# Raw-engine linear attention plus folded FFN with two post-layernorms: a software-pipelined kernel with hand-placed semaphores over five engines

A Trainium2 kernel in raw Bass, reviewed for correctness before it was run.

## The reference

~~~python
import numpy as np
import jax
import jax.numpy as jnp
def _softmax(x, axis=-1):
    return jax.nn.softmax(x, axis=axis)
def _gelu(x):
    return jax.nn.gelu(x, approximate=True)
def _silu(x):
    return jax.nn.silu(x)
def _sigmoid(x):
    return jax.nn.sigmoid(x)
def _layernorm(x, axis=-1, eps=1e-05):
    m = jnp.mean(x, axis=axis, keepdims=True)
    v = jnp.var(x, axis=axis, keepdims=True)
    return (x - m) / jnp.sqrt(v + eps)
def _scatter_add(tgt, idx, src, axis=0):
    return tgt.at[idx].add(src)
def _segment_sum(src, seg, n):
    return jax.ops.segment_sum(src, seg, n)
kernel_name = 'mk_seq_postln_d1_jaxref_r2_4afa4a'
def setup_inputs(seed: int=0):
    np.random.seed(seed)
    _w = jnp.asarray
    def _L0_attn_setup():
        import jax, jax.numpy as jnp
        import numpy as np
        B, S, DIM, H = (2, 1024, 512, 16)
        D = DIM // H
        def _xavier(key, shape):
            a = float(np.sqrt(6.0 / (shape[0] + shape[1])))
            return jax.random.uniform(key, shape, minval=-a, maxval=a, dtype=jnp.float32)
        def _split_heads(t):
            b, s, _ = t.shape
            return t.reshape(b, s, H, D).transpose(0, 2, 1, 3).reshape(b * H, s, D)
        key = jax.random.key(seed)
        ks = jax.random.split(key, 8)
        x = jax.random.normal(ks[0], (B, S, DIM), dtype=jnp.float32)
        Wq = _xavier(ks[1], (DIM, DIM))
        Wk = _xavier(ks[2], (DIM, DIM))
        Wv = _xavier(ks[3], (DIM, DIM))
        Wo = _xavier(ks[4], (DIM, DIM))
        bq = jax.random.normal(ks[5], (DIM,), dtype=jnp.float32) * 0.02
        bk = jax.random.normal(ks[6], (DIM,), dtype=jnp.float32) * 0.02
        bv = jax.random.normal(ks[7], (DIM,), dtype=jnp.float32) * 0.02
        bo = jnp.zeros((DIM,), dtype=jnp.float32)
        return {'x': x, 'Wq': Wq, 'bq': bq, 'Wk': Wk, 'bk': bk, 'Wv': Wv, 'bv': bv, 'Wo': Wo, 'bo': bo}
    _L0_attn_in = _L0_attn_setup()
    def _L0_ffn_setup():
        import jax, jax.numpy as jnp
        import numpy as np
        D_MODEL = 512
        key = jax.random.key(seed)
        k_x, k_w, k_a1, k_a2 = jax.random.split(key, 4)
        x = jax.random.normal(k_x, (4, 1024, D_MODEL), dtype=jnp.float32)
        weight = jax.random.normal(k_w, (D_MODEL, D_MODEL), dtype=jnp.float32) * 0.02
        aux_weight1 = jax.random.normal(k_a1, (D_MODEL, D_MODEL), dtype=jnp.float32) * 0.02
        aux_weight2 = jax.random.normal(k_a2, (D_MODEL, D_MODEL), dtype=jnp.float32) * 0.02
        bias = jnp.zeros((D_MODEL,), dtype=jnp.float32)
        return {'x': x, 'weight': weight, 'aux_weight1': aux_weight1, 'aux_weight2': aux_weight2, 'bias': bias}
    _L0_ffn_in = _L0_ffn_setup()
    _d = {'L0_attn_x': _L0_attn_in['x'], 'L0_attn_Wq': _L0_attn_in['Wq'], 'L0_attn_bq': _L0_attn_in['bq'], 'L0_attn_Wk': _L0_attn_in['Wk'], 'L0_attn_bk': _L0_attn_in['bk'], 'L0_attn_Wv': _L0_attn_in['Wv'], 'L0_attn_bv': _L0_attn_in['bv'], 'L0_attn_Wo': _L0_attn_in['Wo'], 'L0_attn_bo': _L0_attn_in['bo'], 'L0_ffn_weight': _L0_ffn_in['weight'], 'L0_ffn_aux_weight1': _L0_ffn_in['aux_weight1'], 'L0_ffn_aux_weight2': _L0_ffn_in['aux_weight2'], 'L0_ffn_bias': _L0_ffn_in['bias']}
    _x0 = _d['L0_attn_x']
    _d['L0_attn_x'] = jax.random.normal(jax.random.fold_in(jax.random.key(seed), 1), (8, 2048, 512), dtype=_x0.dtype)
    del _x0
    return _d
def reference(L0_attn_x, L0_attn_Wq, L0_attn_bq, L0_attn_Wk, L0_attn_bk, L0_attn_Wv, L0_attn_bv, L0_attn_Wo, L0_attn_bo, L0_ffn_weight, L0_ffn_aux_weight1, L0_ffn_aux_weight2, L0_ffn_bias):
    def _L0_attn_ref(x, Wq, bq, Wk, bk, Wv, bv, Wo, bo):
        import jax, jax.numpy as jnp
        import numpy as np
        B, S, DIM, H = (2, 1024, 512, 16)
        D = DIM // H
        def _xavier(key, shape):
            a = float(np.sqrt(6.0 / (shape[0] + shape[1])))
            return jax.random.uniform(key, shape, minval=-a, maxval=a, dtype=jnp.float32)
        def _split_heads(t):
            b, s, _ = t.shape
            return t.reshape(b, s, H, D).transpose(0, 2, 1, 3).reshape(b * H, s, D)
        b, s, _ = x.shape
        q = _split_heads(x @ Wq.T + bq)
        k = _split_heads(x @ Wk.T + bk)
        v = _split_heads(x @ Wv.T + bv)
        q = jnp.exp(q)
        k = jnp.exp(k)
        kv = jnp.cumsum(k[:, :, :, None] * v[:, :, None, :], axis=1)
        k1 = jnp.cumsum(k, axis=1)
        num = jnp.einsum('zsD,zsDd->zsd', q, kv)
        den = jnp.sum(q * k1, axis=-1, keepdims=True)
        out = num / den
        out = out.reshape(b, H, s, D).transpose(0, 2, 1, 3).reshape(b, s, DIM)
        return out @ Wo.T + bo
    def _L0_ffn_ref(x, weight, aux_weight1, aux_weight2, bias):
        import jax, jax.numpy as jnp
        import numpy as np
        D_MODEL = 512
        h = jnp.einsum('btc,cd->btd', x, weight)
        h = jnp.einsum('btc,cd->btd', h, aux_weight1)
        h = jnp.einsum('btc,cd->btd', h, aux_weight2)
        return jnp.tanh(h + bias)
    x = L0_attn_x
    x = _layernorm(x + _L0_attn_ref(x, L0_attn_Wq, L0_attn_bq, L0_attn_Wk, L0_attn_bk, L0_attn_Wv, L0_attn_bv, L0_attn_Wo, L0_attn_bo), axis=-1)
    x = _layernorm(x + _L0_ffn_ref(x, L0_ffn_weight, L0_ffn_aux_weight1, L0_ffn_aux_weight2, L0_ffn_bias), axis=-1)
    return x
_drawn_inputs = setup_inputs
def setup_inputs(seed=0):
    import zlib
    import numpy as np
    out = dict(_drawn_inputs(seed))
    spreads = {'L0_attn_bo': (0.0, 0.1), 'L0_ffn_bias': (0.0, 0.1)}
    factors = {'L0_attn_Wq': 3.318, 'L0_attn_bq': 8.0, 'L0_attn_bk': 8.0, 'L0_attn_bv': 2.866}
    for name, (base, spread) in spreads.items():
        noise = np.random.default_rng([zlib.crc32(name.encode()), seed]).standard_normal(out[name].shape)
        drawn = base * np.exp(spread * noise) if base else spread * noise
        out[name] = jnp.asarray(drawn.astype(out[name].dtype))
    for name, factor in factors.items():
        out[name] = (out[name] * factor).astype(out[name].dtype)
    return out
~~~

## The kernel

A first version; none has passed the check yet.

The kernel runs causal linear attention, layernorm, a three-matrix FFN with tanh and a second layernorm over 128 tiles of 128 tokens, keeping a per-batch K·V state and a running key sum on chip. Setup folds the FFN weights into one matrix, folds the V bias and output bias into one broadcast row, and splits the weights into float32r high and low parts for three-pass matmuls. Each slot overlaps stages of different tiles: loads and transposes run eight tiles ahead, Q/K projections four ahead by quad, V one ahead, and FFN and store behind. In the slots, the handoffs between compute engines are semaphores counted in tiles, with register values inside the dynamic loop.

~~~python
import concourse.bass as bass
from concourse import mybir
from contextlib import ExitStack
def linear_attention_ffn_kernel(nc, x, wqT, wkT, wvT, woT, bq, bk, bv, bo, w, a1T, a2, bf, out):
    F32 = mybir.dt.float32
    F32R = mybir.dt.float32r
    ALU = mybir.AluOpType
    ACT = mybir.ActivationFunctionType
    P = 128
    B, S, D = x.shape
    NK = D // P
    HD = 32
    HG = P // HD
    QUAD = 4
    NI = S // P
    NT = NI * B
    EPS = 1e-5
    Q_SHIFT = 8.0
    XIN = 4
    assert B == 2 * QUAD and NI >= 3
    x_t = x.rearrange("b (i p) d -> b i p d", p=P)
    out_t = out.rearrange("b (i p) d -> b i p d", p=P)
    ctx = ExitStack()
    with ctx:
        def sb(name, shape, dt=F32):
            return ctx.enter_context(nc.sbuf_tensor(name, shape, dt))
        def sem(name):
            return ctx.enter_context(nc.semaphore(name))
        WqH, WqL, WkH, WkL, WvH, WvL, WoH, WoL, WfH, WfL = [
            sb(n, [P, NK, D], F32R) for n in
            ("WqH", "WqL", "WkH", "WkL", "WvH", "WvL", "WoH", "WoL", "WfH", "WfL")]
        xin = sb("xin", [P, XIN, D])
        xres = sb("xres", [P, 2, D])
        xTH = sb("xTH", [P, 2, NK, QUAD * P], F32R)
        xTL = sb("xTL", [P, 2, NK, QUAD * P], F32R)
        QT = sb("QT", [P, 2, NK, QUAD * P])
        KT = sb("KT", [P, 2, NK, QUAD * P])
        V = sb("V", [P, 2, D])
        A = sb("A", [P, HG, NK, P])
        Ktok = sb("Ktok", [P, D])
        qk1 = sb("qk1", [P, NK, P])
        o = sb("o", [P, NK, P])
        oH = sb("oH", [P, NK, P], F32R)
        oL = sb("oL", [P, NK, P], F32R)
        r = sb("r", [P, D])
        x1 = sb("x1", [P, 2, D])
        x1H = sb("x1H", [P, NK, P], F32R)
        x1L = sb("x1L", [P, NK, P], F32R)
        z = sb("z", [P, D])
        y = sb("y", [P, 2, D])
        state = sb("state", [P, B, NK, HD])
        k1 = sb("k1", [P, B, NK])
        cbc = sb("cbc", [P, D])
        bfbc = sb("bfbc", [P, D])
        bcol = sb("bcol", [P, 3, NK])
        ident = sb("ident", [P, P])
        blockones = sb("blockones", [P, P])
        ones = sb("ones", [P, P])
        bnst = sb("bnst", [P, 2, 6])
        mv1 = sb("mv1", [P, 2])
        mv2 = sb("mv2", [P, 2])
        ve = sb("ve", [P, 2])
        rstd = sb("rstd", [P, 2])
        mhalf = sb("mhalf", [P, 1])
        SC = ctx.enter_context(nc.psum_tensor("SC", [P, HG, NK * P], F32))
        G = [ctx.enter_context(nc.psum_tensor(f"G{i}", [P, D], F32)) for i in range(4)]
        den_ps, oproj_ps, ktr_ps, qproj_ps = G[0], G[1], G[2], G[3]
        num_ps, x1tr_ps, kproj_ps, state_ps = G[0], G[1], G[2], G[3]
        ffn_ps, v_ps, xtr_ps = G[0], G[1], G[2]
        den_done, scores_done, oproj_done, ktr_done, qproj_done, num_done, x1tr_done, kproj_done, state_done, \
            ffn_done, v_done, xtr_done = [sem(n) for n in (
                "den_done", "scores_done", "oproj_done", "ktr_done", "qproj_done", "num_done", "x1tr_done",
                "kproj_done", "state_done", "ffn_done", "v_done", "xtr_done")]
        scores_out = [sem(f"scores_out{j}") for j in range(HG)]
        ktok_ready, q_ready, k_ready, oh_ready, x1h_ready, tanh_ready, v_ready, xh_ready = [sem(n) for n in (
            "ktok_ready", "q_ready", "k_ready", "oh_ready", "x1h_ready", "tanh_ready", "v_ready", "xh_ready")]
        recip_ready, r_ready, bn1_ready, stats1_ready, x1_ready, o_ready, x1l_ready, state_ready, qk1_ready, \
            z_ready, bn2_ready, stats2_ready, out_ready, xl_ready = [sem(n) for n in (
                "recip_ready", "r_ready", "bn1_ready", "stats1_ready", "x1_ready", "o_ready", "x1l_ready",
                "state_ready", "qk1_ready", "z_ready", "bn2_ready", "stats2_ready", "out_ready", "xl_ready")]
        scan_ready = sem("scan_ready")
        k1_ready = sem("k1_ready")
        masked = sem("masked")
        ve1_ready, rstd1_ready, ve2_ready, rstd2_ready, ol_ready, y_ready, xb_ready = [sem(n) for n in (
            "ve1_ready", "rstd1_ready", "ve2_ready", "rstd2_ready", "ol_ready", "y_ready", "xb_ready")]
        xin_loaded = [sem(f"xin_loaded{i}") for i in range(B)]
        xres_loaded = [sem(f"xres_loaded{i}") for i in range(B)]
        out_stored = [sem(f"out_stored{i}") for i in range(B)]
        small_loaded = sem("small_loaded")
        ffn_w_loaded, wq_loaded, wk_loaded, wv_loaded, wo_loaded = [sem(n) for n in (
            "ffn_w_loaded", "wq_loaded", "wk_loaded", "wv_loaded", "wo_loaded")]
        a12_done, a12_ready, wf_done, c_done = sem("a12_done"), sem("a12_ready"), sem("wf_done"), sem("c_done")
        hi_ready, lo_ready, setup_ready = sem("hi_ready"), sem("lo_ready"), sem("setup_ready")
        ones_zeroed, ident_zeroed, ident_ready, consts_ready, bvrep_ready, bq_ready = [sem(n) for n in (
            "ones_zeroed", "ident_zeroed", "ident_ready", "consts_ready", "bvrep_ready", "bq_ready")]
        a1T_raw, a2_raw = QT[:, 0], QT[:, 1]
        w_raw, wq_raw = KT[:, 0], KT[:, 1]
        wk_raw, wv_raw, wo_raw = QT[:, 0], QT[:, 1], KT[:, 0]
        a12 = A[:, :, :, :].rearrange("p h g q -> p h (g q)")
        bvrep = xres[:, 0, :].rearrange("p (k q) -> p k q", k=NK)
        def wait(engine, semaphore, value):
            if not isinstance(value, int) or value > 0:
                engine.wait_ge(semaphore, value)
        def wait_before(engine, *waits):
            engine.wait_ge(setup_ready, 1)
            for semaphore, value in waits:
                wait(engine, semaphore, value)
        class Chunk:
            def __init__(self, it, engine=None):
                self.it = it
                if engine is not None:
                    self.tiles = {n: engine.compute_val(it * B + n) for n in range(1 - B, 2 * B + 2)}
                    self.loads = {n: engine.compute_val(it * 16 + n * 16) for n in range(0, 3)}
            def count(self, n):
                return min(self.it * B + n, NT) if isinstance(self.it, int) else self.tiles[n]
            def quad_count(self, n):
                return self.count((n // QUAD + 1) * QUAD)
            def dma_count(self, n):
                return (self.it + n // B + 1) * 16 if isinstance(self.it, int) else self.loads[n // B + 1]
            def exists(self, n):
                return not isinstance(self.it, int) or 0 <= B * self.it + n < NT
        def run_slots(engine, slot, ahead, behind):
            for t in range(-ahead, B):
                slot(Chunk(t // B), t % B)
            with engine.Fori(1, NI - 1) as it:
                c = Chunk(it, engine)
                for k in range(B):
                    slot(c, k)
            for t in range(NT - B, NT + behind):
                slot(Chunk(t // B), t % B)
        block = ctx.enter_context(nc.Block())
        @block.sync
        def _(sp):
            def wview(a):
                return a.rearrange("(k p) n -> p k n", p=P)
            sp.dma_start(a1T_raw, wview(a1T)).then_inc(ffn_w_loaded, 16)
            sp.dma_start(a2_raw, wview(a2)).then_inc(ffn_w_loaded, 16)
            sp.dma_start(w_raw, wview(w)).then_inc(ffn_w_loaded, 16)
            sp.dma_start(bcol[:, 0, :], bq).then_inc(small_loaded, 16)
            sp.dma_start(bcol[:, 1, :], bk).then_inc(small_loaded, 16)
            sp.dma_start(bcol[:, 2, :], bv).then_inc(small_loaded, 16)
            sp.dma_start(cbc[:], bo.partition_broadcast(P)).then_inc(small_loaded, 16)
            sp.dma_start(bfbc[:], bf.partition_broadcast(P)).then_inc(small_loaded, 16)
            sp.dma_start(wq_raw, wview(wqT)).then_inc(wq_loaded, 16)
            sp.wait_ge(a12_done, NK)
            sp.dma_start(wk_raw, wview(wkT)).then_inc(wk_loaded, 16)
            sp.dma_start(wv_raw, wview(wvT)).then_inc(wv_loaded, 16)
            sp.wait_ge(wf_done, NK)
            sp.dma_start(wo_raw, wview(woT)).then_inc(wo_loaded, 16)
            def slot(c, k):
                if c.exists(k + 8):
                    wait_before(sp, (xtr_done, c.count(k + 5)))
                    n = k + 8
                    sp.dma_start(xin[:, n % XIN, :], x_t[n % B, c.it + n // B]).then_inc(xin_loaded[n % B], 16)
                if c.exists(k + 1):
                    if isinstance(c.it, int) and c.it * B + k == -1:
                        sp.wait_ge(c_done, 1)
                    wait_before(sp, (r_ready, c.count(k)))
                    n = k + 1
                    sp.dma_start(xres[:, n % 2, :], x_t[n % B, c.it + n // B]).then_inc(xres_loaded[n % B], 16)
                if c.exists(k - 2):
                    wait_before(sp, (out_ready, c.count(k - 1)))
                    n = k - 2
                    sp.dma_start(out_t[n % B, c.it + n // B], y[:, n % 2, :]).then_inc(out_stored[n % B], 16)
            run_slots(sp, slot, 8, 2)
            for n in range(B):
                sp.wait_ge(out_stored[n], 16 * NI)
        @block.tensor
        def _(pe):
            pe.wait_ge(ffn_w_loaded, 48)
            for m in range(NK):
                for k in range(NK):
                    last = nc.tensor.matmul(SC[:, m, :], a1T_raw[:, k, m * P:(m + 1) * P], a2_raw[:, k, :],
                                            start=(k == 0), stop=(k == NK - 1))
                last.then_inc(a12_done, 1)
            for m in range(NK):
                if m == 0:
                    pe.wait_ge(a12_ready, NK)
                for k in range(NK):
                    last = nc.tensor.matmul(G[m][:, :], w_raw[:, k, m * P:(m + 1) * P], a12[:, k, :],
                                            start=(k == 0), stop=(k == NK - 1))
                last.then_inc(wf_done, 1)
            pe.wait_ge(bvrep_ready, NK)
            pe.wait_ge(wo_loaded, 16)
            for k in range(NK):
                last = nc.tensor.matmul(SC[:, 0, :], bvrep[:, k, :], wo_raw[:, k, :],
                                        start=(k == 0), stop=(k == NK - 1))
            last.then_inc(c_done, 1)
            pe.wait_ge(ident_ready, 1)
            pe.wait_ge(consts_ready, 2)
            pe.wait_ge(setup_ready, 1)
            def three_pass(out, statH, statL, movH, movL):
                for k in range(NK):
                    nc.tensor.matmul(out, statH(k), movH(k), start=(k == 0), stop=False)
                    nc.tensor.matmul(out, statH(k), movL(k), start=False, stop=False)
                    last = nc.tensor.matmul(out, statL(k), movH(k), start=False, stop=(k == NK - 1))
                return last
            def slot(c, k):
                b = k % QUAD
                s = (k // QUAD) % 2
                cols = slice(b * P, (b + 1) * P)
                att = c.exists(k)
                ffn = c.exists(k - 1)
                proj = c.exists(k + 4)
                def scores(groups):
                    for g in groups:
                        for j in range(HG):
                            h = slice(j * HD, (j + 1) * HD)
                            last = nc.tensor.matmul(SC[:, j, g * P:(g + 1) * P], KT[h, s, g, cols],
                                                    QT[h, s, g, cols], start=True, stop=True)
                    return last
                if att:
                    wait(pe, qk1_ready, c.count(k + 1))
                    wait(pe, z_ready, c.count(k - 1))
                    nc.tensor.matmul(den_ps[:, :], blockones[:], qk1[:, :, :].rearrange("p g q -> p (g q)"),
                                     start=True, stop=True).then_inc(den_done, 1)
                    wait(pe, k_ready, c.quad_count(k))
                    for j in range(HG):
                        wait(pe, scores_out[j], c.count(k))
                    scores(range(0, NK // 2))
                if ffn:
                    wait(pe, oh_ready, c.count(k))
                    wait(pe, ol_ready, c.count(k))
                    wait(pe, v_ready, c.count(k + 1))
                    three_pass(oproj_ps[:, :], lambda k: oH[:, k, :], lambda k: oL[:, k, :],
                               lambda k: WoH[:, k, :], lambda k: WoL[:, k, :]).then_inc(oproj_done, 1)
                if att:
                    scores(range(NK // 2, NK)).then_inc(scores_done, 1)
                    wait(pe, xl_ready, c.count(k + 8))
                    for g in range(NK):
                        last = nc.tensor.transpose(ktr_ps[:, g * P:(g + 1) * P], KT[:, s, g, cols], ident[:])
                    last.then_inc(ktr_done, 1)
                if proj:
                    ns = 1 - s
                    wait(pe, xl_ready, c.quad_count(k + 4))
                    wait(pe, state_ready, c.count(k))
                    three_pass(qproj_ps[:, :], lambda f: WqH[:, f, b * P:(b + 1) * P],
                               lambda f: WqL[:, f, b * P:(b + 1) * P], lambda f: xTH[:, ns, f, :],
                               lambda f: xTL[:, ns, f, :]).then_inc(qproj_done, 1)
                if att:
                    wait_before(pe, (recip_ready, c.count(k + 1)), (state_ready, c.count(k - 7)))
                    bt = k % B
                    for g in range(NK):
                        for j in range(HG):
                            h = slice(j * HD, (j + 1) * HD)
                            nc.tensor.matmul(num_ps[h, g * P:(g + 1) * P], state[h, bt, g, :], QT[h, s, g, cols],
                                             start=(g == 0), stop=False, skip_group_check=True)
                    wait(pe, v_ready, c.count(k + 1))
                    wait(pe, masked, c.count(k + 1))
                    for g in range(NK):
                        for j in range(HG):
                            h = slice(j * HD, (j + 1) * HD)
                            f0 = g * P + j * HD
                            last = nc.tensor.matmul(num_ps[h, g * P:(g + 1) * P], V[:, k % 2, f0:f0 + HD],
                                                    A[:, j, g, :], start=False, stop=True, skip_group_check=True)
                    last.then_inc(num_done, 1)
                if ffn:
                    wait(pe, x1_ready, c.count(k))
                    wait(pe, r_ready, c.count(k))
                    for g in range(NK):
                        last = nc.tensor.transpose(x1tr_ps[:, g * P:(g + 1) * P],
                                                   x1[:, (k - 1) % 2, g * P:(g + 1) * P], ident[:])
                    last.then_inc(x1tr_done, 1)
                if proj:
                    if att:
                        wait(pe, ktok_ready, c.count(k + 1))
                    else:
                        wait(pe, xl_ready, c.count(k + 8))
                    three_pass(kproj_ps[:, :], lambda f: WkH[:, f, b * P:(b + 1) * P],
                               lambda f: WkL[:, f, b * P:(b + 1) * P], lambda f: xTH[:, ns, f, :],
                               lambda f: xTL[:, ns, f, :]).then_inc(kproj_done, 1)
                if att:
                    wait(pe, ktok_ready, c.count(k + 1))
                    if proj:
                        wait(pe, q_ready, c.count(k + 5))
                    else:
                        wait(pe, state_ready, c.count(k))
                    for g in range(NK):
                        for j in range(HG):
                            f0 = g * P + j * HD
                            last = nc.tensor.matmul(state_ps[j * HD:(j + 1) * HD, g * HD:(g + 1) * HD],
                                                    Ktok[:, f0:f0 + HD], V[:, k % 2, f0:f0 + HD],
                                                    start=True, stop=True)
                    last.then_inc(state_done, 1)
                if ffn:
                    wait(pe, x1h_ready, c.count(k))
                    wait(pe, x1l_ready, c.count(k))
                    wait(pe, o_ready, c.count(k + 1))
                    three_pass(ffn_ps[:, :], lambda f: x1H[:, f, :], lambda f: x1L[:, f, :],
                               lambda f: WfH[:, f, :], lambda f: WfL[:, f, :]).then_inc(ffn_done, 1)
                if c.exists(k + 1):
                    n = k + 1
                    ncols = slice(n % QUAD * P, (n % QUAD + 1) * P)
                    vs = (n // QUAD) % 2
                    wait(pe, x1l_ready, c.count(k))
                    three_pass(v_ps[:, :], lambda f: xTH[:, vs, f, ncols], lambda f: xTL[:, vs, f, ncols],
                               lambda f: WvH[:, f, :], lambda f: WvL[:, f, :]).then_inc(v_done, 1)
                if c.exists(k + 8):
                    n = k + 8
                    wait(pe, xin_loaded[n % B], c.dma_count(n))
                    wait(pe, xl_ready, c.count(k + 8))
                    if proj:
                        wait(pe, k_ready, c.count(k + 5))
                    for g in range(NK):
                        last = nc.tensor.transpose(xtr_ps[:, g * P:(g + 1) * P],
                                                   xin[:, n % XIN, g * P:(g + 1) * P], ident[:])
                    last.then_inc(xtr_done, 1)
            run_slots(pe, slot, 8, 1)
        @block.scalar
        def _(act):
            for m in range(NK):
                act.wait_ge(a12_done, m + 1)
                nc.scalar.activation(a12[:, m, :], SC[:, m, :], ACT.Copy).then_inc(a12_ready, 1)
            for m in range(NK):
                act.wait_ge(wf_done, m + 1)
                nc.scalar.activation(WfH[:, m, :], G[m][:, :], ACT.Copy).then_inc(hi_ready, 1)
            for loaded, hi, raw in ((wq_loaded, WqH, wq_raw), (wk_loaded, WkH, wk_raw),
                                    (wv_loaded, WvH, wv_raw), (wo_loaded, WoH, wo_raw)):
                act.wait_ge(loaded, 16)
                nc.scalar.activation(hi[:, :, :], raw, ACT.Copy).then_inc(hi_ready, 1)
            act.wait_ge(small_loaded, 80)
            act.wait_ge(bq_ready, 1)
            act.wait_ge(setup_ready, 1)
            def slot(c, k):
                b = k % QUAD
                ns = 1 - (k // QUAD) % 2
                att = c.exists(k)
                ffn = c.exists(k - 1)
                proj = c.exists(k + 4)
                if att:
                    wait(act, scores_done, c.count(k + 1))
                    wait(act, num_done, c.count(k))
                    for j in range(HG):
                        nc.scalar.activation(A[:, j, :, :].rearrange("p g q -> p (g q)"), SC[:, j, :],
                                             ACT.Copy).then_inc(scores_out[j], 1)
                    wait(act, ktr_done, c.count(k + 1))
                    wait(act, state_done, c.count(k))
                    nc.scalar.activation(Ktok[:, :], ktr_ps[:, :], ACT.Copy).then_inc(ktok_ready, 1)
                if proj:
                    wait(act, qproj_done, c.count(k + 5))
                    wait(act, num_done, c.quad_count(k - 4))
                    nc.scalar.activation(QT[:, ns, b, :], qproj_ps[:, :], ACT.Exp,
                                         bias=bcol[:, 0, b:b + 1]).then_inc(q_ready, 1)
                if ffn:
                    wait(act, x1tr_done, c.count(k))
                    wait(act, ffn_done, c.count(k - 1))
                    nc.scalar.activation(x1H[:, :, :].rearrange("p g q -> p (g q)"), x1tr_ps[:, :],
                                         ACT.Copy).then_inc(x1h_ready, 1)
                if att:
                    wait(act, o_ready, c.count(k + 1))
                    wait(act, oproj_done, c.count(k))
                    nc.scalar.activation(oH[:, :, :], o[:, :, :], ACT.Copy).then_inc(oh_ready, 1)
                if proj:
                    wait(act, kproj_done, c.count(k + 5))
                    wait(act, num_done, c.quad_count(k - 4))
                    nc.scalar.activation(KT[:, ns, b, :], kproj_ps[:, :], ACT.Exp,
                                         bias=bcol[:, 1, b:b + 1]).then_inc(k_ready, 1)
                if ffn:
                    wait(act, z_ready, c.count(k))
                    nc.scalar.activation(z[:, :], z[:, :], ACT.Tanh).then_inc(tanh_ready, 1)
                if c.exists(k + 1):
                    wait(act, v_done, c.count(k + 2))
                    wait(act, state_done, c.count(k))
                    nc.scalar.activation(V[:, (k + 1) % 2, :], v_ps[:, :], ACT.Copy).then_inc(v_ready, 1)
                if c.exists(k + 8):
                    wait(act, xtr_done, c.count(k + 9))
                    nc.scalar.activation(xTH[:, (k // QUAD) % 2, :, b * P:(b + 1) * P],
                                         xtr_ps[:, :].rearrange("p (g q) -> p g q", g=NK),
                                         ACT.Copy).then_inc(xh_ready, 1)
            run_slots(act, slot, 8, 1)
        @block.vector
        def _(dve):
            for n in range(HG):
                nc.vector.memset(blockones[n * HD:(n + 1) * HD, :], 0.0).then_inc(ones_zeroed, 1)
            dve.wait_ge(ones_zeroed, HG)
            for n in range(HG):
                last = nc.vector.memset(blockones[n * HD:(n + 1) * HD, n * HD:(n + 1) * HD], 1.0)
            last.then_inc(consts_ready, 1)
            nc.vector.memset(state[:, :, :, :], 0.0)
            nc.vector.memset(k1[:, :, :], 0.0)
            nc.vector.memset(ones[:], 1.0)
            nc.vector.memset(bvrep, 1.0).then_inc(consts_ready, 1)
            dve.wait_ge(consts_ready, 2)
            dve.wait_ge(small_loaded, 80)
            nc.vector.tensor_scalar(bcol[:, 0, :], bcol[:, 0, :], -Q_SHIFT, None, ALU.add).then_inc(bq_ready, 1)
            for c in range(NK):
                nc.vector.tensor_scalar(bvrep[:, c, :], bvrep[:, c, :], bcol[:, 2, c:c + 1], None,
                                        ALU.mult).then_inc(bvrep_ready, 1)
            for m in range(NK):
                dve.wait_ge(hi_ready, m + 1)
                nc.vector.tensor_tensor(WfL[:, m, :], G[m][:, :], WfH[:, m, :].bitcast(F32),
                                        ALU.subtract).then_inc(lo_ready, 1)
            for n, (lo, hi, raw) in enumerate(((WqL, WqH, wq_raw), (WkL, WkH, wk_raw), (WvL, WvH, wv_raw),
                                               (WoL, WoH, wo_raw))):
                dve.wait_ge(hi_ready, NK + n + 1)
                nc.vector.tensor_tensor(lo[:, :, :], raw, hi[:, :, :].bitcast(F32),
                                        ALU.subtract).then_inc(lo_ready, 1)
            dve.wait_ge(c_done, 1)
            dve.wait_ge(lo_ready, NK + 4)
            nc.vector.tensor_tensor(cbc[:, :], cbc[:, :], SC[:, 0, :], ALU.add).then_inc(setup_ready, 1)
            def slot(c, k):
                b = k % QUAD
                bt = k % B
                if c.exists(k):
                    wait(dve, den_done, c.count(k + 1))
                    wait(dve, oh_ready, c.count(k))
                    wait(dve, ol_ready, c.count(k))
                    nc.vector.reciprocal(o[:, :, :].rearrange("p g q -> p (g q)"),
                                         den_ps[:, :]).then_inc(recip_ready, 1)
                if c.exists(k - 2):
                    wait(dve, y_ready, c.count(k - 1))
                    nc.vector.bn_stats(bnst[:, 1, :], y[:, k % 2, :]).then_inc(bn2_ready, 1)
                    wait_before(dve, (bn2_ready, c.count(k - 1)), (rstd2_ready, c.count(k - 2)))
                    nc.vector.bn_aggr(mv2[:, :], bnst[:, 1, :]).then_inc(stats2_ready, 1)
                if c.exists(k - 1):
                    wait(dve, oproj_done, c.count(k))
                    wait(dve, xb_ready, c.count(k))
                    wait(dve, x1_ready, c.count(k - 1))
                    nc.vector.tensor_tensor(r[:, :], oproj_ps[:, :], xres[:, (k - 1) % 2, :],
                                            ALU.add).then_inc(r_ready, 1)
                    wait(dve, r_ready, c.count(k))
                    nc.vector.bn_stats(bnst[:, 0, :], r[:, :]).then_inc(bn1_ready, 1)
                    wait_before(dve, (bn1_ready, c.count(k)))
                    nc.vector.bn_aggr(mv1[:, :], bnst[:, 0, :]).then_inc(stats1_ready, 1)
                if c.exists(k - 2):
                    wait(dve, rstd2_ready, c.count(k - 1))
                    wait(dve, stats2_ready, c.count(k - 1))
                    nc.vector.tensor_scalar(y[:, k % 2, :], y[:, k % 2, :], mv2[:, 0:1], rstd[:, 1:2],
                                            ALU.subtract, ALU.mult).then_inc(out_ready, 1)
                if c.exists(k - 1):
                    wait(dve, rstd1_ready, c.count(k))
                    wait(dve, y_ready, c.count(k - 2))
                    nc.vector.tensor_scalar(x1[:, (k - 1) % 2, :], r[:, :], mv1[:, 0:1], rstd[:, 0:1],
                                            ALU.subtract, ALU.mult).then_inc(x1_ready, 1)
                if c.exists(k):
                    wait(dve, num_done, c.count(k + 1))
                    wait(dve, recip_ready, c.count(k + 1))
                    oflat = o[:, :, :].rearrange("p g q -> p (g q)")
                    nc.vector.tensor_tensor(oflat, num_ps[:, :], oflat, ALU.mult).then_inc(o_ready, 1)
                if c.exists(k - 1):
                    wait(dve, x1h_ready, c.count(k))
                    nc.vector.tensor_tensor(x1L[:, :, :].rearrange("p g q -> p (g q)"), x1tr_ps[:, :],
                                            x1H[:, :, :].rearrange("p g q -> p (g q)").bitcast(F32),
                                            ALU.subtract).then_inc(x1l_ready, 1)
                if c.exists(k):
                    wait(dve, state_done, c.count(k + 1))
                    sflat = state[:, bt, :, :].rearrange("p g d -> p (g d)")
                    nc.vector.tensor_tensor(sflat, state_ps[:, 0:NK * HD], sflat, ALU.add).then_inc(state_ready, 1)
                if c.exists(k + 1):
                    n = k + 1
                    nb, nq = n % B, (n // QUAD) % 2
                    ncols = slice(n % QUAD * P, (n % QUAD + 1) * P)
                    wait(dve, k_ready, c.quad_count(n))
                    wait(dve, den_done, c.count(k + 1))
                    wait(dve, k1_ready, c.count(k - 6))
                    for g in range(NK):
                        last = nc.vector.tensor_tensor_scan(qk1[:, g, :], ones[:], KT[:, nq, g, ncols],
                                                            k1[:, nb, g:g + 1], ALU.mult, ALU.add)
                    last.then_inc(scan_ready, 1)
                    wait(dve, scan_ready, c.count(k + 2))
                    nc.vector.tensor_copy(k1[:, nb, :], qk1[:, :, P - 1]).then_inc(k1_ready, 1)
                    wait(dve, k1_ready, c.count(k + 2))
                    nc.vector.tensor_tensor(qk1[:, :, :], qk1[:, :, :], QT[:, nq, :, ncols],
                                            ALU.mult).then_inc(qk1_ready, 1)
                if c.exists(k - 1):
                    wait(dve, ffn_done, c.count(k))
                    wait(dve, y_ready, c.count(k - 1))
                    nc.vector.tensor_tensor(z[:, :], ffn_ps[:, :], bfbc[:, :], ALU.add).then_inc(z_ready, 1)
                if c.exists(k + 8):
                    xs = (k // QUAD) % 2
                    wait(dve, xh_ready, c.count(k + 9))
                    nc.vector.tensor_tensor(xTL[:, xs, :, b * P:(b + 1) * P],
                                            xtr_ps[:, :].rearrange("p (g q) -> p g q", g=NK),
                                            xTH[:, xs, :, b * P:(b + 1) * P].bitcast(F32),
                                            ALU.subtract).then_inc(xl_ready, 1)
            run_slots(dve, slot, 8, 2)
        @block.gpsimd
        def _(pool):
            nc.gpsimd.memset(mhalf[:], -0.5)
            nc.gpsimd.memset(ident[:], 0.0).then_inc(ident_zeroed, 1)
            pool.wait_ge(ident_zeroed, 1)
            nc.gpsimd.affine_select(out=ident[:], in_=ident[:], compare_op=ALU.not_equal, fill=1.0, base=0,
                                    pattern=[[-1, P]], channel_multiplier=1).then_inc(ident_ready, 1)
            pool.wait_ge(ident_ready, 1)
            pool.wait_ge(setup_ready, 1)
            def slot(c, k):
                if c.exists(k - 2):
                    wait_before(pool, (stats2_ready, c.count(k - 1)))
                    nc.gpsimd.tensor_scalar(ve[:, 1:2], mv2[:, 1:2], EPS, None, ALU.add).then_inc(ve2_ready, 1)
                    wait(pool, ve2_ready, c.count(k - 1))
                    wait(pool, out_ready, c.count(k - 2))
                    nc.gpsimd.tensor_tensor(rstd[:, 1:2], ve[:, 1:2], mhalf[:, :], ALU.pow).then_inc(rstd2_ready, 1)
                if c.exists(k - 1):
                    wait_before(pool, (stats1_ready, c.count(k)))
                    nc.gpsimd.tensor_scalar(ve[:, 0:1], mv1[:, 1:2], EPS, None, ALU.add).then_inc(ve1_ready, 1)
                    wait(pool, ve1_ready, c.count(k))
                    wait(pool, x1_ready, c.count(k - 1))
                    nc.gpsimd.tensor_tensor(rstd[:, 0:1], ve[:, 0:1], mhalf[:, :], ALU.pow).then_inc(rstd1_ready, 1)
                if c.exists(k):
                    for j in range(HG):
                        wait_before(pool, (scores_out[j], c.count(k + 1)))
                        last = nc.gpsimd.affine_select(out=A[:, j, :, :], in_=A[:, j, :, :], compare_op=ALU.is_ge,
                                                fill=0.0, base=0, pattern=[[0, NK], [1, P]],
                                                channel_multiplier=-1)
                    last.then_inc(masked, 1)
                    wait(pool, oh_ready, c.count(k + 1))
                    wait(pool, oproj_done, c.count(k))
                    nc.gpsimd.tensor_tensor(oL[:, :, :], o[:, :, :], oH[:, :, :].bitcast(F32),
                                            ALU.subtract).then_inc(ol_ready, 1)
                if c.exists(k - 1):
                    wait(pool, tanh_ready, c.count(k))
                    n = k - 1
                    wait(pool, out_stored[(k - 3) % B], c.dma_count(k - 3))
                    nc.gpsimd.tensor_tensor(y[:, n % 2, :], z[:, :], x1[:, n % 2, :], ALU.add).then_inc(y_ready, 1)
                if c.exists(k):
                    wait(pool, xres_loaded[k], c.dma_count(k))
                    nc.gpsimd.tensor_tensor(xres[:, k % 2, :], xres[:, k % 2, :], cbc[:, :],
                                            ALU.add).then_inc(xb_ready, 1)
            run_slots(pool, slot, 0, 2)
def kernel(**inputs):
    import numpy as np
    import concourse.bacc as bacc
    from concourse.bass_utils import run_bass_kernel_spmd
    def by_partition(v):
        return np.ascontiguousarray(np.asarray(v).reshape(-1, 128).T)
    def transposed(m):
        return np.ascontiguousarray(np.asarray(m).T)
    arrays = {
        "x": np.ascontiguousarray(inputs["L0_attn_x"]),
        "wqT": transposed(inputs["L0_attn_Wq"]),
        "wkT": transposed(inputs["L0_attn_Wk"]),
        "wvT": transposed(inputs["L0_attn_Wv"]),
        "woT": transposed(inputs["L0_attn_Wo"]),
        "bq": by_partition(inputs["L0_attn_bq"]),
        "bk": by_partition(inputs["L0_attn_bk"]),
        "bv": by_partition(inputs["L0_attn_bv"]),
        "bo": np.ascontiguousarray(inputs["L0_attn_bo"]),
        "wT": transposed(inputs["L0_ffn_weight"]),
        "a1T": transposed(inputs["L0_ffn_aux_weight1"]),
        "a2": np.ascontiguousarray(inputs["L0_ffn_aux_weight2"]),
        "bf": np.ascontiguousarray(inputs["L0_ffn_bias"]),
    }
    nc = bacc.Bacc("TRN2", target_bir_lowering=False, num_devices=1)
    aps = [nc.dram_tensor(n, a.shape, mybir.dt.from_np(a.dtype), kind="ExternalInput").ap()
           for n, a in arrays.items()]
    out = nc.dram_tensor("out", arrays["x"].shape, mybir.dt.float32, kind="ExternalOutput").ap()
    linear_attention_ffn_kernel(nc, *aps, out)
    result = run_bass_kernel_spmd(nc, [arrays], core_ids=[0])
    return result.results[0]["out"]
~~~

## The check

The check is the build for the chip, then a run in the instruction-level simulator with its race detector on. The run must end, and the outputs must be finite and agree with the reference within bounds. The ways it can end:

A. it passes
B. a data race: two accesses to the same memory (SBUF, PSUM or DRAM) that nothing orders, a PSUM bank conflict among them
C. a semaphore race: a wait that different increments can meet, or an increment or clear that is not ordered with a wait and can change what the wait sees
D. deadlock or hang: instructions wait on each other for ever, whether the build finds the cycle, the simulator stops, or the run times out
E. NaN or inf turns up in an output or on the way
F. wrong values: finite, but they differ from the reference by more than the check allows
G. a read of memory that was never written or still holds another tile's data, or an access out of bounds
H. the build refuses the kernel: no space, an operand or instruction that the hardware rules do not allow, or a check of the builder such as low-precision accumulation
I. the chip stops the program with an error

## The review, before the run

Slot t handles attention for tile t, the FFN for t-1, projection for the quad of t+4, V for t+1 and the transpose of t+8.

**Space.** SBUF sums to about 208,800 bytes per partition, against about 212,992 usable. `SC` takes four PSUM banks and `G` the other four. There are about 91 semaphores.

**Setup.** `wk_raw`/`wv_raw` reuse the A1/A2 area after `a12_done` reaches 4, and `wo_raw` reuses `w_raw` after `wf_done` reaches 4. `bvrep` lives in `xres[:, 0]`; the first residual load waits for `c_done`. DVE raises `setup_ready` only after `lo_ready` reaches 8 and `c_done`, so the raw weights in QT/KT are dead by then.

**PSUM banks.**
- G0 (den, num, ffn): ordered by `recip_ready` k+1, `o_ready` k+1 and `z_ready` k-1. At t=1 there was no ffn, but `qk1_ready` 2 follows the `o` multiply in DVE order.
- G1 (oproj, x1tr, v): ordered by `r_ready` k, `x1l_ready` k and `v_ready` k+1.
- G2 (ktr, kproj, xtr): ordered by `xl_ready` k+8, `ktok_ready` k+1 and `k_ready` k+5.
- G3 (qproj, state): ordered by `state_ready` k and `q_ready` k+5. In slots -3 to 0 the earlier xtr wait on `k_ready` covers the previous Q exp.
- SC: PE waits on all four `scores_out[j]`. Row tile j always writes bank j.

**Doubtful: G2 in the tail.** Slot 120 has a kproj but no xtr. In slot 121 the ktr waits only on `xl_ready` 128 and `k_ready` 124, while the read of kproj from slot 120 raises `k_ready` to 125. PE has already waited on `v_ready` 122 before oproj. ACT's V copy follows that K exp in its queue, so the read is ordered.

**Doubtful: `mv2`.** `bn_aggr` rewrites it without a direct wait on the previous normalise. `oh_ready`, or `y_ready` in the last two slots, follows a later DVE instruction, so in-order completion covers it.

**Accumulation bits in num.** `start=(g == 0)` clears each quadrant's bits over the whole bank; g=1..3 then overwrite, and the A·V matmuls add. This matches the zero region in the Trainium skill's "PSUM — Partial Sum Buffer". The four column tiles use different quadrants.

**SBUF reuse.**
- xin has four slots: `xtr_done` t+5 frees tile t+4.
- xres has two: `r_ready` t frees t-1.
- y has two: `out_stored` of t-3.
- x1 has two: `y_ready` t-2.
- V has two: `state_done` t.
- QT/KT wait for `num_done` of the whole previous quad; DVE's reads precede it through `qk1_ready`.
- xT columns are rewritten in slot n after V(n) read them in slot n-1.
- `k1` waits `k_ready` by quad and `k1_ready` k-6.

**Counts.** Chunks -1 and 0 are unrolled, 1 to 14 loop, 15 and the tail are unrolled. Offsets needed run from -7 to 16, inside the table from -7 to 17. Stores reach tile 127 at t=129, and SP waits for 256 per batch. Each batch DMA semaphore has one transfer in flight.

**Deadlock.** The within-slot chain is den, recip, scores, oproj, r, rstd1, x1, mask, num, o, x1tr, x1H, x1L, ffn, z, tanh, y. Each engine's queue agrees with it. When t%4 is 3 the scan needs `k_ready` t+5 of the same slot, and kproj does not depend on that scan.

**Maths.** `wT`, `a1T` and `a2` give W·A1·A2. The V bias passes through num/den unchanged. The -8 shift on Q cancels and keeps exp in range. The mask keeps query ≥ key. Head layout g*128+32j+d agrees in den, num and state. High/low splitting keeps near-fp32 accuracy. Exp and tanh are in one table set.

**Uninitialised reads.** State, k1, ones and `blockones` are set before `consts_ready` 2. Only 128 columns of `state_ps` are read.

**Least trust.** The builder side: 28 `compute_val` results per engine, `ALU.pow` as a GpSimd `tensor_tensor`, and GpSimd writing float32r `oL`. After that come the hazards ordered only through a later instruction on the same engine.

A 0.62, B 0.11, C 0.03, D 0.05, E 0.01, F 0.05, G 0.02, H 0.10, I 0.01

Forecast: A

## The result

The version passed the check.

## Why

No earlier try is shown, so the explanation rests on this one pass and on the code. These are orderings and counts that it rests on, with what a small slip would change.

**G2 in the tail.** With 128 tiles the last `xtr` is in slot 119, because `c.exists(k + 8)` fails from 120 on. Slot 120 still runs `kproj` into G2, and slot 121 transposes K into G2 again. The nearby waits show only `xl_ready` 128 and `k_ready` 124, one short of the exp that reads slot 120's projection. The cover is PE's earlier `wait(pe, v_ready, c.count(k + 1))`, value 122 in slot 121. ACT raises that count after the K exp in its queue. Moving the V copy ahead of the K exp would remove this cover.

**QT read by DVE.** The product with `QT[:, nq, :, ncols]` has no wait on `q_ready`. In slot -1 it relies on `wait(dve, k_ready, c.quad_count(n))`; from slot 0 on, DVE's earlier wait on `state_done` covers it too, because PE's state matmuls wait for `q_ready` k+5 while projections run. ACT issues the Q exp of a slot before the K exp, so the fourth `k_ready` of a quad implies all four Q blocks. Swapping those two ACT blocks would leave the last Q block of the first quad unordered.

**G0 and G1.** The next `den` waits for `z_ready` k-1, which is the read of the previous `ffn`. `num` waits for `recip_ready` k+1 and `ffn` for `o_ready` k+1. In G1, `oproj` waits for `v_ready` k+1, `x1tr` for `r_ready` k and V for `x1l_ready` k. One less in `z_ready`, `recip_ready` or `v_ready` would let PE write a bank still being read. The other three are backed by waits that PE makes anyway: `x1l_ready` k follows the `o` multiply in DVE's queue, `x1_ready` k follows `r`, and `ffn` already waits for `x1l_ready` k before V.

**Accumulation in num.** Only `start=(g == 0)` clears bits. Its zero region is the whole bank on the quadrant it writes, so later column groups find clear bits and overwrite, and the A·V matmuls then add. Setting `start` on every g would clear the bits of finished groups, and their A·V matmul would overwrite the state term and give wrong values.

**Recurrence within a batch.** Tile t continues tile t-8. `state_ready` at `c.count(k - 7)` covers tile t-8 for `num`, and `k1_ready` at `c.count(k - 6)` covers tile t-7 for the scan of t+1. One less in either would drop the direct guard on the carried value, though earlier waits on the same semaphores imply it too.

**DMA counts.** `xin_loaded`, `xres_loaded` and `out_stored` have one semaphore per batch. The next load of a batch is eight tiles later, behind `xtr_done` or `r_ready`. A single semaphore for the four-deep `xin` would let increments of one load meet the wait for another. `ffn_w_loaded` and `small_loaded` are shared, but are waited on only at their full 48 and 80.

**Register counts.** In the loop `count` has no clamp. The last trip, 14, with offset 16 gives 128, exactly NT. Trip 15 runs unrolled, where `min` and `exists` apply.

**Numbers.** The factor from `Q_SHIFT` cancels between `num` and `den`. The V bias is exact as a constant row, since the attention weights sum to one. The high and low parts keep three of the four products.

The pass does not show how wide the error margin was. Nor does it show which implied orderings the race detector needed: no run with a wait removed is shown, so each slip above is not run.

## On a chip

A chip run is not shown. The float32r splitting, GpSimd `pow` and the accuracy of the Exp and Tanh tables are shown only as the simulator models them; the skill page "ScalarE: Activation LUTs" reports exp errors of up to 165 ULP measured on trn2 for inputs in [1,2), and 187 computed from the tables over [-10,10]. The code also writes one PSUM bank and quadrant from 32-row state matmuls and then from 128-row A·V matmuls, and the PSUM page's collision measurements do not cover that mix of tile sizes.

## The review in hindsight

The forecast was right. The step that decided it was to find G2's missing wait in slot 121, put numbers to it (`k_ready` 124 against the needed 125), and close it with `v_ready` 122 and ACT's queue order instead of calling it a race.

Two arguments were looser than they could be. For `mv2` the review went round through `oh_ready` and `y_ready`. The nearer line is the wait on `bn2_ready` just before `bn_aggr`: that `bn_stats` stands after the previous normalise in DVE's queue, so its completion implies the normalise is done.

The review also never named DVE's read of QT without a `q_ready` wait. It says only that DVE's reads of QT and KT come before the overwrite, which is the other direction. In slot -1 the read holds because of the order of the Q and K exps on ACT; from slot 0 on, `state_done` covers it as well. In slot -1 it belongs to the class that the review put second under least trust, hazards ordered only through a later instruction on the same engine, but deserved a line of its own.

Its builder concerns (`compute_val` results, GpSimd `pow`, a float32r output from GpSimd) did not come true.

## What to carry to other kernels

In a hand-synchronised pipeline, check the first and last slots separately: when a stage stops existing, a wait inside it that also protected another stage goes with it. For each buffer without a direct wait, find the later instruction on the same engine whose semaphore implies the access, and treat that engine's issue order as part of the synchronisation. Do not carry this over to DMAs, which may complete out of issue order even on one queue. Give each DMA in flight its own semaphore, or wait only for the full sum, because partial completions of several transfers can add up to a count that looks finished. When column groups share a PSUM bank, count which matmul clears the accumulation bits.
